# A change to a kernel

A Trainium2 kernel in raw Bass. Each change is traced through the code before it is run; then its result is given, and at the end why.

## The inputs

From the reference program:

~~~python
kernel_name = 'mk_adj_preln_d4_adj_512_a4b08d'
~~~

The reference program's inputs, by name, type and shape:

~~~text
x: float32 [2708, 512]
adj: float32 [2708, 2708]
L0_gnn_W: float32 [512, 512]
L0_gnn_a: float32 [1024, 1]
L0_gnn_wtrans: float32 [1024, 512]
L1_gnn_W: float32 [512, 512]
L1_gnn_a1: float32 [64, 8]
L1_gnn_a2: float32 [64, 8]
L1_gnn_a_ln: float32 [64]
L1_gnn_b_ln: float32 [64]
L2_gnn_W: float32 [512, 512]
L3_gnn_weight: float32 [512, 512]
L3_gnn_bias: float32 [512]
L3_gnn_node_w: float32 [512, 1]
L3_gnn_edge_w: float32 [512, 512]
~~~

## The kernel

This version passes the check below. Parts that the changes do not touch are left out, as marked.

~~~python
from contextlib import ExitStack
import concourse.bass as bass
from concourse import mybir
F32 = mybir.dt.float32
F16 = mybir.dt.float16
BF16 = mybir.dt.bfloat16
ALU = mybir.AluOpType
ACT = mybir.ActivationFunctionType
AXX = mybir.AxisListType.X
RMAX = bass.bass_isa.ReduceOp.max
RADD = bass.bass_isa.ReduceOp.add
P = 128
N = 2708
T = -(-N // P)
NP = T * P
LAST = N - (T - 1) * P
D = 512
KC = D // P
H = 8
# ... lines 20 to 27 left out
CHUNKS = [(0, 2), (2, 4), (6, 6), (12, 6), (18, 4)]
def free(t):
    return t + 1
def done(t):
    return t + 3
def ds(start, size):
    return bass.ds(start, size)
# ... lines 35 to 37 left out
class Kit:
    def __init__(self, nc, stack, prefix):
        self.nc, self.stack, self.prefix, self.semaphores = nc, stack, prefix, []
    def sb(self, name, shape, dt=F32):
        return self.stack.enter_context(self.nc.sbuf_tensor(f"{self.prefix}_{name}", [P] + list(shape), dt))
    def ps(self, name, shape, dt=F32):
        return self.stack.enter_context(self.nc.psum_tensor(f"{self.prefix}_{name}", [P] + list(shape), dt))
    def sems(self, names):
        made = [self.nc.alloc_semaphore(f"{self.prefix}_{n}") for n in names.split()]
# ... lines 47 to 51 left out
def flat(ap):
    return ap.rearrange("p o d -> p (o d)")
def tiles(ap):
    return ap.rearrange("(t p) d -> p t d", p=P)
def moments(dve, t, b, x_all, stats, mv, std, s, gate):
    if not isinstance(t, int) or t >= 2:
        wait_count(dve, s["nmr"], t - 1, gate)
    dve.bn_stats(stats[:, b, :], flat(x_all[:, ds(t, 1), :])).then_inc(s["stats"], 1)
    wait_count(dve, s["stats"], t + 1, gate)
    dve.bn_aggr(mv[:, b, :], stats[:, b, :]).then_inc(s["mv"], 1)
    wait_count(dve, s["mv"], t + 1, gate)
    dve.tensor_scalar(std[:, b:b + 1], mv[:, b, 1:2], 1e-5, None, ALU.add).then_inc(s["var"], 1)
def root(act, t, b, std, s):
    act.wait_ge(s["var"], t + 1)
    act.activation(std[:, b:b + 1], std[:, b:b + 1], ACT.Sqrt).then_inc(s["std"], 1)
def shift(dve, t, b, mv, std, rstd, nmr, h_ready, s, gate):
    if not isinstance(t, int) or t >= 2:
        wait_count(dve, h_ready, t - 1, gate)
    wait_count(dve, s["std"], t + 1, gate)
    dve.reciprocal(rstd[:, b:b + 1], std[:, b:b + 1]).then_inc(s["rstd"], 1)
    wait_count(dve, s["rstd"], t + 1, gate)
    dve.scalar_tensor_tensor(nmr[:, b:b + 1], mv[:, b, 0:1], -1.0, rstd[:, b:b + 1], ALU.mult, ALU.mult).then_inc(s["nmr"], 1)
def pipeline(eng, *stages, before=()):
    far = max(lead for lead, _ in stages)
    end = (T - far) // 2 * 2
    actions = {t: [act for at, act in before if at == t] for t, _ in before}
    def step(t):
        for lead, stage in stages:
            if 0 <= t + lead < T:
                stage(t + lead, (t + lead) % 2)
    for t in range(min(-far, *actions), 0) if actions else range(-far, 0):
        for action in actions.get(t, ()):
            action()
        step(t)
    cuts = sorted({0, end} | {t for t in actions if 0 <= t < end})
    for first, stop in zip(cuts, cuts[1:]):
        for action in actions.get(first, ()):
            action()
        with eng.Fori(first, stop - 1, 2) as t:
            for b in range(2):
                for lead, stage in stages:
                    stage(t + b + lead, (b + lead) % 2)
    for t in range(end, T):
        for action in actions.get(t, ()):
            action()
        step(t)
def split_weights(dve, w, w_hi, w_lo, s):
    dve.tensor_scalar(w_hi[:], w[:], WS, None, ALU.mult).then_inc(s["w_hi"], 1)
    dve.wait_ge(s["w_hi"], 1)
    dve.scalar_tensor_tensor(w_lo[:], w[:], WS, w_hi[:], ALU.mult, ALU.subtract).then_inc(s["w_lo"], 1)
def split_product(pe, out, a_hi, a_lo, b_hi, b_lo, columns):
    for k in range(KC):
        pe.matmul(out, a_hi[:, k, :], b_hi[:, k, columns], start=(k == 0), stop=False, skip_group_check=True)
        pe.matmul(out, a_hi[:, k, :], b_lo[:, k, columns], start=False, stop=False, skip_group_check=True)
        last = pe.matmul(out, a_lo[:, k, :], b_hi[:, k, columns], start=False, stop=(k == KC - 1), skip_group_check=True)
    return last
# ... lines 108 to 111 left out
class Chain:
# ... lines 113 to 123 left out
    def scale(self, out, a, s1, op0=ALU.mult, s2=None, op1=ALU.bypass):
# ... lines 125 to 134 left out
    def choose(self, out, small, is_small):
        self.pair(small, small, out, ALU.subtract)
        self.pair(small, small, is_small)
        self.pair(out, out, small, ALU.add)
# ... lines 139 to 165 left out
def answers(act, asked, answered, questions):
    for n, (out, function, of, scale) in enumerate(questions):
        act.wait_ge(asked, n + 1)
        act.activation(out, of, function, scale=scale).then_inc(answered, 1)
def setup(nc, dram, keep):
    with ExitStack() as stack:
        kit = Kit(nc, stack, "setup")
        (loaded, made) = kit.sems("loaded made")
        with nc.Block() as block:
            @block.sync
            def _(sp):
                sp.dma_start(keep["ident"][:], dram["ident"]).then_inc(loaded, 16)
                sp.wait_ge(loaded, 16)
            @block.vector
            def _(dve):
                dve.wait_ge(loaded, 16)
                dve.tensor_copy(keep["ident16"][:], keep["ident"][:]).then_inc(made, 1)
            @block.gpsimd
            def _(pool):
                pool.memset(keep["ones16"][:], 1.0).then_inc(made, 1)
                pool.wait_ge(made, 2)
        kit.close()
def prep0(nc, dram, keep):
# ... lines 189 to 195 stand in the diff
        wt, avec = kit.sb("wt", [KC, D]), kit.sb("avec", [KC, 2])
        stats, mv = kit.sb("stats", [2, 6]), kit.sb("mv", [2, 2])
# ... lines 198 to 219 stand in the diff
                    if c == 0:
                        sp.dma_start(wt[:], dram["w0t"].rearrange("(k p) n -> p k n", p=P)).then_inc(a_in, 16)
                        sp.dma_start(avec[:], dram["a0"]).then_inc(a_in, 16)
                    if c < 2:
                        sp.dma_start(w[:, :, c * D:(c + 1) * D],
                                     dram["wtr0"][c * D:(c + 1) * D, :].rearrange("(k p) n -> p k n", p=P)).then_inc(w_in, 16)
                sp.wait_ge(uvt_copied, 1)
                sp.dma_start(dram["rows"][0:2 * T, :], uvT[0:2 * T, :]).then_inc(rows_out, 16)
                sp.wait_ge(rows_out, 16)
            @block.scalar
            def _(act):
                def normalise(t, b):
# ... lines 232 to 242 stand in the diff
                act.sem_inc(tp_ready, 2)
                pipeline(act, (2, high), (4, lambda t, b: root(act, t, b, std, s)), (3, normalise), (0, finish))
            @block.tensor
            def _(pe):
                pe.wait_ge(a_in, 32)
                for m in range(KC):
                    for k in range(KC):
                        last = pe.matmul(small[:, 0, 2 * m:2 * m + 2], wt[:, k, m * P:(m + 1) * P], avec[:, k, :],
# ... lines 251 to 275 stand in the diff
                    last = pe.matmul(main[:, 0, of], ones32[:], zsum[:, of], start=True, stop=True, skip_group_check=True)
                last.then_inc(cs_ready, 1)
            @block.gpsimd
            def _(pool):
                pool.memset(ones32[:], 1.0)
                pool.memset(zsum[:], 0.0).then_inc(zero_made, 1)
                pool.wait_ge(zero_made, 1)
                def add(t, b):
                    wait_count(pool, z_lo_done, done(t), gate)
                    for n, part in enumerate((z_hi, z_lo)):
                        if n == 1 or not isinstance(t, int) or t > 0:
                            wait_count(pool, zsum_made, 2 * t + n, gate)
                        pool.tensor_tensor(zsum[:], zsum[:], flat(part[:, ds(t, 1), :]), ALU.add).then_inc(zsum_made, 1)
                add(0, 0)
                add(1, 1)
                with pool.Fori(2, T - 1, 2) as t:
                    for b in range(2):
                        add(t + b, b)
            @block.vector
            def _(dve):
                def weights():
                    dve.wait_ge(wa_made, 1)
                    dve.tensor_copy(w[:, :, 2 * D:NX], small[:, 0, 0:2 * KC].rearrange("p (m s) -> p m s", s=2)).then_inc(wa_copied, 1)
# ... lines 299 to 307 stand in the diff
                def low(t, b):
                    dve.wait_ge(z_hi_done, t + 1)
# ... lines 310 to 320 stand in the diff
def attention0(nc, dram, keep):
    with ExitStack() as stack:
        kit = Kit(nc, stack, "m0")
        HJ = T // 2
        at32 = kit.sb("at32", [2, HJ, BW])
        at16 = kit.sb("at16", [2, HJ, BW], F16)
        u_row, v_row, g_row = kit.sb("u_row", [2, BW]), kit.sb("v_row", [NP]), kit.sb("g_row", [2, 2, BW])
        HN = NP // 2
        a_rows, am, dropped = kit.sb("a_rows", [2, HN]), kit.sb("am", [2, HN], BF16), kit.sb("dropped", [HN], BF16)
        vx, top, sign = kit.sb("vx", [2, 2, 2]), kit.sb("top", [2, 2]), kit.sb("sign", [2, 2])
# ... lines 331 to 335 left out
        p_hi, p_lo = kit.sb("p_hi", [4, 2, BW], F16), kit.sb("p_lo", [4, 2, BW], F16)
# ... lines 337 to 340 left out
        acc = kit.ps("acc", [2, 2, D])
        rowsum = kit.ps("rowsum", [512])
        g_all = kit.ps("g_all", [4, P])
        z, cs = (keep["z_hi"], keep["z_lo"]), keep["cs0"]
        ones, iso, uv = keep["ones16"], keep["iso"], keep["uv"]
# ... lines 346 to 349 left out
        (rows_in, x_in, r_ready, sc_done, e_done, pm_done, hi_done, lo_done, p_done, acc_free, link,
         y_ready, ye_ready, yp_ready, x_ready, x_out, gate, neg_done, am_made, ext_done, ext_link, diag_made, g_made,
         g_ready, ones_made, v_made, dropped_made) = kit.sems(
            "rows_in x_in r_ready sc_done e_done pm_done hi_done lo_done p_done acc_free link "
            "y_ready ye_ready yp_ready x_ready x_out gate neg_done am_made ext_done ext_link diag_made g_made "
# ... lines 355 to 368 left out
        with nc.Block() as block:
            @block.sync
            def _(sp):
                for ring in (sc_done, neg_done, e_done, pm_done, hi_done, lo_done, ext_done):
                    sp.sem_inc(ring, 2)
# ... lines 374 to 377 left out
                for out in (*at16_out, x_out):
# ... lines 379 to 384 left out
                def load_mask(ib, half):
                    js = slice(half * HJ, (half + 1) * HJ)
# ... lines 387 to 389 left out
                def store_mask(ib, half):
                    js = slice(half * HJ, (half + 1) * HJ)
                    wait_count(sp, at16_ready[half], ib + 2, gate)
                    sp.dma_start(block_of(dram["at16"][:, :, js, :], ib), at16[:, half]).then_inc(at16_out[half], 16)
                def load_x(ib):
                    wait_count(sp, x_out, ib * 16 + 16, gate)
                    sp.dma_start(x[:], block_of(x_blocks("x0"), ib)).then_inc(x_in, 16)
                def store_x(ib):
                    wait_count(sp, x_ready, ib + 2, gate)
                    sp.dma_start(block_of(x_blocks("x1"), ib), x[:]).then_inc(x_out, 16)
# ... lines 400 to 427 left out
                sp.wait_ge(x_out, 16 * (IB + 1))
# ... lines 429 to 431 left out
            def _(pool):
                def convert(ib, half, part):
                    if part == 0:
                        pool.wait_ge(at16_out[half], ib * 16 + 16)
                        wait_count(pool, at_in[half], ib * 16 + 16, gate)
                    last = pool.tensor_copy(at16[:, half, part], at32[:, half, part])
                    if part == HJ - 1:
                        last.then_inc(at16_ready[half], 1)
                def finish(ib, piece):
                    q, half = divmod(piece % 4, 2)
                    of = slice(half * D // 2, (half + 1) * D // 2)
# ... lines 443 to 448 left out
                    if piece < 4:
                        pool.tensor_tensor(yp[:, q, of], yp[:, q, of], x[:, q, of], ALU.add).then_inc(yp_ready, 1)
                    else:
                        last = pool.tensor_tensor(x[:, q, of], yp[:, q, of], ym[:, q, of], ALU.add)
                        if piece == 7:
                            last.then_inc(x_ready, 1)
                def negative(ib, gb, j):
# ... lines 456 to 458 left out
                    wait_count(pool, e_done, free(ib * T + j), gate)
                    pool.tensor_tensor(sc[:, j % 2, 1, :], g_row[:, gb, 1, :], r[:, j % 2, :], ALU.subtract).then_inc(neg_done, 1)
# ... lines 461 to 473 left out
            def _(act):
                def relu(ib, gb, j):
                    wait_count(act, sc_done, free(ib * T + j), gate)
                    if j == 0:
                        act.wait_ge(u_in[gb], (ib - gb) * 8 + 16)
                    act.activation(r[:, j % 2, :], u_row[:, gb, :], ACT.Relu,
                                   bias=keep["v08"][:, j:j + 1], scale=0.8).then_inc(r_ready, 1)
                def exp(ib, j):
                    act.wait_ge(sc_done, done(ib * T + j))
                    act.wait_ge(pm_done, free(ib * T + j))
                    v = keep["v02"][:, j:j + 1]
                    act.activation(e[:, j % 2, 0], sc[:, j % 2, 0], ACT.Exp, bias=v)
                    act.wait_ge(neg_done, done(ib * T + j))
                    act.activation(e[:, j % 2, 1], sc[:, j % 2, 1], ACT.Exp, bias=negv[:, j:j + 1]).then_inc(e_done, 1)
                def high(ib, gb, j):
                    act.wait_ge(pm_done, done(ib * T + j))
                    act.wait_ge(p_done, ib * T + j + 1)
                    act.activation(p_hi[:, ring4(gb, j)], pm[:, j % 2], ACT.Copy).then_inc(hi_done, 1)
# ... lines 492 to 498 left out
                def mask_rows(ib, i):
                    c = ib * 4 + i
                    act.wait_ge(piece_in[i % 2], (c - i % 2) * 8 + 16)
                    act.wait_ge(ext_done, free(c))
                    act.activation(am[:, i % 2, :], a_rows[:, i % 2, :], ACT.Copy, scale=BIG, bias=-BIG).then_inc(am_made, 1)
# ... lines 504 to 508 left out
                def g_rows(ib, gb):
                    act.wait_ge(g_made, ib + 1)
                    act.activation(g_row[:, gb].rearrange("p s i -> p (s i)"), g_all[:].rearrange("p n i -> p (n i)"),
                                   ACT.Copy).then_inc(g_ready, 1)
# ... lines 513 to 539 left out
            def _(dve):
                def scores(ib, gb, j):
                    dve.wait_ge(r_ready, ib * T + j + 1)
                    dve.wait_ge(e_done, free(ib * T + j))
# ... lines 544 to 546 left out
                def mask(ib, j):
# ... lines 548 to 550 left out
                    dve.wait_ge(hi_done, free(ib * T + j))
                    dve.wait_ge(lo_done, free(ib * T + j))
# ... lines 553 to 558 left out
                def low(ib, gb, j):
# ... lines 560 to 605 left out
                def shifts(ib):
# ... lines 607 to 612 left out
                    of = ds(2 * ib, 2)
# ... lines 614 to 624 left out
                        last = dve.tensor_scalar(diag[:, n, :], keep["ident"][:], g[:, n // 2, n % 2:n % 2 + 1], None, ALU.mult)
# ... lines 626 to 697 left out
def prep1(nc, dram, keep):
    with ExitStack() as stack:
        kit = Kit(nc, stack, "p1")
        x_all, h = kit.sb("x_all", [T, D]), kit.sb("h", [2, D])
        hT_hi, hT_lo = kit.sb("hT_hi", [2, KC, P], F16), kit.sb("hT_lo", [2, KC, P], F16)
        NX = D + 2 * H
        w = kit.sb("w", [KC, NX])
        w_hi, w_lo = kit.sb("w_hi", [KC, NX], F16), kit.sb("w_lo", [KC, NX], F16)
# ... lines 706 to 708 left out
        stats, mv = kit.sb("stats", [2, 6]), kit.sb("mv", [2, 2])
        std, rstd, nmr = kit.sb("std", [2]), kit.sb("rstd", [2]), kit.sb("nmr", [2])
# ... lines 711 to 715 left out
        tp = kit.ps("tp", [2, KC, P])
        main = kit.ps("main", [2, D])
        small = kit.ps("small", [2, 256])
# ... lines 719 to 729 left out
        with nc.Block() as block:
# ... lines 731 to 758 left out
            def _(act):
                def normalise(t, b):
                    act.wait_ge(s["nmr"], t + 1)
                    act.wait_ge(tp_ready, free(t))
                    act.activation(h[:, b, :], flat(x_all[:, ds(t, 1), :]), ACT.Relu,
                                   bias=nmr[:, b:b + 1], scale=rstd[:, b:b + 1]).then_inc(h_ready, 1)
# ... lines 765 to 783 left out
                def transpose(t, b):
                    pe.wait_ge(h_ready, t + 1)
                    pe.wait_ge(lo_done, free(t))
                    for k in range(KC):
                        last = pe.transpose(tp[:, b, k, :], h[:, b, k * P:(k + 1) * P], keep["ident"][:])
                    last.then_inc(tp_ready, 1)
# ... lines 790 to 812 left out
            def _(dve):
# ... lines 814 to 844 left out
                def split(t, b):
                    dve.wait_ge(hi_ready, t + 1)
                    dve.tensor_tensor(hT_lo[:, b], tp[:, b], hT_hi[:, b], ALU.subtract).then_inc(lo_done, 1)
                def dots(t, b):
# ... lines 849 to 887 left out
YW = DH + 1
BLOCKS = [(2 * i, min(2, IB - 2 * i)) for i in range(-(-IB // 2))]
def attention1(nc, dram, keep):
    with ExitStack() as stack:
        kit = Kit(nc, stack, "m1")
        NB = len(BLOCKS)
        COMBINE_AT, DIVIDE_AT, SUM_AT = 6, 15, 17
        RB = 8
        ring = lambda b, n, j: ((b * NB + n) * T + j) % RB
# ... lines 897 to 905 left out
        lowp, both = kit.sb("lowp", [4, 2, YW]), kit.sb("both", [2, 4, 2, YW])
        num, part = kit.sb("num", [4, YW]), kit.sb("part", [4, YW])
# ... lines 908 to 942 left out
        with nc.Block() as block:
# ... lines 944 to 984 left out
            def _(pool):
# ... lines 986 to 990 left out
                def numerator(k, b, n):
# ... lines 992 to 994 left out
                    of = lambda f: f[:, ds(k, 1), t0:t0 + nt].rearrange("p o t -> p (o t)").unsqueeze(2).broadcast_to([P, nt, YW])
# ... lines 996 to 1035 left out
            def _(act):
                def split(k, b, n):
                    hi = y12[:, b, :, 0, 0, :] if n == 0 else y2[:, b, :, 0, :]
                    lo = y12[:, b, :, 1, 0, :] if n == 0 else y2[:, b, :, 1, :]
                    if n == 0:
                        act.wait_ge(head_done, free(k))
                    act.wait_ge(yf_made, 4 * k + 2 * n + 2)
                    act.activation(hi, yf[:], ACT.Copy).then_inc(yhi_made, 1)
                    if n == 1:
                        act.wait_ge(yhi_made, 2 * k + 2)
                        act.activation(y12[:, b, :, 0, 1, :], hi, ACT.Copy, scale=-1.0)
                    act.wait_ge(diff_made, 2 * k + n + 1)
                    if n == 1:
                        act.activation(y12[:, b, :, 1, 1, :], yf[:], ACT.Copy, scale=-LS)
                    act.activation(lo, yf[:], ACT.Copy, scale=LS).then_inc(ylo_made, 1)
                def low(k, n):
# ... lines 1052 to 1178 left out
def prep2(nc, dram, keep):
    with ExitStack() as stack:
        kit = Kit(nc, stack, "p2")
        x_all, h = kit.sb("x_all", [T, D]), kit.sb("h", [2, D])
        hT_hi, hT_lo = kit.sb("hT_hi", [2, KC, P], F16), kit.sb("hT_lo", [2, KC, P], F16)
        w = kit.sb("w", [KC, D])
        w_hi, w_lo = kit.sb("w_hi", [KC, D], F16), kit.sb("w_lo", [KC, D], F16)
        y, low, el = kit.sb("y", [2, 6, D]), kit.sb("low", [6, D]), kit.sb("el", [6, D])
        aln, bln = kit.sb("aln", [DH]), kit.sb("bln", [DH])
        stats, mv = kit.sb("stats", [2, 6]), kit.sb("mv", [2, 2])
        std, rstd, nmr = kit.sb("std", [2]), kit.sb("rstd", [2]), kit.sb("nmr", [2])
# ... lines 1190 to 1192 left out
        tp = kit.ps("tp", [2, KC, P])
        main = kit.ps("main", [2, D])
        xs_hi, xs_lo, gcol = keep["xs_hi"], keep["xs_lo"], keep["gcol"]
        x_in = kit.sems(" ".join(f"x_in{c}" for c in range(len(CHUNKS))))
        x_out = kit.sems(" ".join(f"x_out{c}" for c in range(len(CHUNKS))))
# ... lines 1198 to 1209 left out
        with nc.Block() as block:
# ... lines 1211 to 1245 left out
            def _(act):
# ... lines 1247 to 1250 left out
                def normalise(t, b):
# ... lines 1252 to 1254 left out
                    act.activation(h[:, b, :], flat(x_all[:, ds(t, 1), :]), ACT.Relu,
                                   bias=nmr[:, b:b + 1], scale=rstd[:, b:b + 1]).then_inc(h_ready, 1)
# ... lines 1257 to 1262 left out
                def finish(t, b):
# ... lines 1264 to 1266 left out
                    act.activation(sq[:, b, 1, :], main[:, b, :], ACT.Square, scale=1 / WS).then_inc(msq_made, 1)
                act.sem_inc(tp_ready, 2)
                pipeline(act, (2, high), (4, lambda t, b: root(act, t, b, std, s)), (3, normalise), (0, finish),
                         before=[(-4 if c == 1 else t0 - 8, lambda c=c: exp(c)) for c, (t0, n) in enumerate(CHUNKS)] +
                                [(t0, lambda c=c: act.wait_ge(x_out[c], 16)) for c, (t0, n) in enumerate(CHUNKS)])
# ... lines 1272 to 1278 left out
                for c in LOW_BY_ACT:
                    t0, n = CHUNKS[c]
                    act.wait_ge(diff_made, t0 + n)
                    act.activation(xs_lo[:, t0:t0 + n, :], x_all[:, t0:t0 + n, :], ACT.Copy, scale=LS).then_inc(used, 1)
                act.wait_ge(g_made, 1)
                act.activation(gcol[:, :, 1], ga, ACT.Copy, scale=LS).then_inc(used, 1)
            @block.tensor
            def _(pe):
                def transpose(t, b):
                    pe.wait_ge(h_ready, t + 1)
                    pe.wait_ge(lo_done, free(t))
                    for k in range(KC):
                        last = pe.transpose(tp[:, b, k, :], h[:, b, k * P:(k + 1) * P], keep["ident"][:])
                    last.then_inc(tp_ready, 1)
                def products(t, b):
                    pe.wait_ge(lo_done, done(t))
                    pe.wait_ge(msq_made, free(t))
                    split_product(pe, main[:, b, :], hT_hi[:, b], hT_lo[:, b], w_hi, w_lo, slice(0, D)).then_inc(prod_done, 1)
                pipeline(pe, (2, transpose), (1, products),
                         before=[(-1, lambda: pe.wait_ge(s["w_lo"], 1))])
            @block.vector
            def _(dve):
                def weights():
                    dve.wait_ge(w_in, 16)
                    split_weights(dve, w, w_hi, w_lo, s)
                def elu(c):
                    t0, n = CHUNKS[c]
                    yc, xc = y[:, c % 2, 0:n, :], x_all[:, t0:t0 + n, :]
                    dve.wait_ge(y_made, c + 1)
                    dve.tensor_scalar(low[:, 0:n, :], yc, 0.0, None, ALU.min).then_inc(low_made, 1)
# ... lines 1309 to 1313 left out
                def residual(c):
                    t0, n = CHUNKS[c]
                    xc = x_all[:, t0:t0 + n, :]
                    dve.wait_ge(sum_made, c + 1)
                    dve.wait_ge(el_made, c + 1)
                    dve.tensor_tensor(xc, xc, el[:, 0:n, :], ALU.add).then_inc(x_made, 1)
                    dve.wait_ge(x_made, c + 1)
                def split(t, b):
                    dve.wait_ge(hi_ready, t + 1)
                    dve.tensor_tensor(hT_lo[:, b], tp[:, b], hT_hi[:, b], ALU.subtract).then_inc(lo_done, 1)
                    dve.wait_ge(hsq_made, t + 1)
                    dve.tensor_reduce(ssq[:, 0, ds(t, 1)], sq[:, b, 0, :], AXX, ALU.add).then_inc(hss_done, 1)
# ... lines 1326 to 1328 left out
                pipeline(dve, (2, split), (5, lambda t, b: moments(dve, t, b, x_all, stats, mv, std, s, gate)),
                         (4, lambda t, b: shift(dve, t, b, mv, std, rstd, nmr, h_ready, s, gate)), (0, finish),
                         before=[(-4, weights)] + [(-3 if c == 1 else t0 - 6, lambda c=c: residual(c)) for c, (t0, n) in enumerate(CHUNKS)] +
                                [(-4 if c == 1 else t0 - 8, lambda c=c: elu(c)) for c, (t0, n) in enumerate(CHUNKS)])
# ... lines 1333 to 1356 left out
                ch.pair(ga, ga, gcol[:, :, 0], ALU.subtract)
                dve.sem_inc(g_made, 1)
                dve.memset(gcol[:, :, 2], 1.0).then_inc(used, 1)
                def difference(t, b):
                    dve.wait_ge(hi_made, t + 1)
                    dve.scalar_tensor_tensor(flat(x_all[:, ds(t, 1), :]), flat(x_all[:, ds(t, 1), :]), co[:, ds(t, 1)],
                                             flat(xs_hi[:, ds(t, 1), :]), ALU.mult, ALU.subtract).then_inc(diff_made, 1)
                loop_tiles(dve, difference)
                for c, (t0, n) in enumerate(CHUNKS):
                    if c not in LOW_BY_ACT:
                        dve.wait_ge(diff_made, t0 + n)
                        dve.tensor_scalar(xs_lo[:, t0:t0 + n, :], x_all[:, t0:t0 + n, :], LS, None, ALU.mult).then_inc(used, 1)
        kit.close()
def midpoint2(nc, dram, keep):
    with ExitStack() as stack:
        kit = Kit(nc, stack, "m2")
        HJ = T // 2
        at = kit.sb("at", [2, HJ, BW], F16)
# ... lines 1375 to 1377 left out
        hi = kit.ps("hi", [2, D])
        lo = kit.ps("lo", [2, D])
        small = kit.ps("small", [2, 512])
        xs_hi, xs_lo, gcol, factor = keep["xs_hi"], keep["xs_lo"], keep["gcol"], keep["factor"]
        at_in, r_out = kit.sems("at_in0 at_in1"), kit.sems("r_out0 r_out1")
        (prod_done, half_used, low_made, nom_made, sm_made, acc_free, nsq_made, rel_made, rsq_made, ss_done, link, asked,
         answered, gate) = kit.sems(
            "prod_done half_used low_made nom_made sm_made acc_free nsq_made rel_made rsq_made ss_done link asked "
# ... lines 1386 to 1391 left out
        with nc.Block() as block:
            @block.sync
            def _(sp):
                for ring in (acc_free, nom_made, rsq_made, ss_done):
                    sp.sem_inc(ring, 2)
# ... lines 1397 to 1419 left out
            def _(pe):
                def tile(ib, q):
                    pe.wait_ge(acc_free, free(2 * ib + q))
                    for j in range(T):
# ... lines 1424 to 1429 left out
                        last = pe.matmul(small[:, q, 0:3], a, gcol[:, j, :], **ends)
                        if j == HJ - 1 and q == 1:
                            last.then_inc(half_used, 1)
                        if j == T - 1:
                            last.then_inc(prod_done, 1)
                            if q == 1:
                                pe.wait_ge(prod_done, 2 * ib + 2)
# ... lines 1437 to 1439 left out
            def _(act):
                def tile(ib, q):
                    t = 2 * ib + q
                    act.wait_ge(prod_done, t + 1)
                    act.wait_ge(nom_made, free(t))
                    act.activation(lowp[:, q, :], lo[:, q, :], ACT.Copy, scale=1 / LS).then_inc(low_made, 1)
                    act.wait_ge(nom_made, done(t))
                    act.wait_ge(ss_done, free(t))
# ... lines 1448 to 1454 left out
            def _(dve):
                def tile(ib, q):
                    t = 2 * ib + q
                    dve.wait_ge(prod_done, t + 1)
                    dve.tensor_copy(sm[:, :, ds(t, 1)], small[:, q, 0:3].unsqueeze(2)).then_inc(sm_made, 1)
                    dve.wait_ge(low_made, t + 1)
                    dve.wait_ge(rsq_made, free(t))
# ... lines 1462 to 1492 left out
                ch.invert(nn, nn)
                ch.pair(un, un, nn)
                ch.pair(un, un, rr)
                ch.tanh(th, un, t1, t2, ee)
                ch.scale(rr, rr, 1e-30, ALU.max)
                ch.invert(rr, rr)
                ch.pair(factor[:], th, rr)
        kit.close()
def prep3(nc, dram, keep):
# ... lines 1502 to 1508 stand in the diff
        r = kit.sb("r", [6, D])
        stats, mv = kit.sb("stats", [2, 6]), kit.sb("mv", [2, 2])
# ... lines 1511 to 1517 stand in the diff
        s_hi, s_lo, e_hi, e_lo, node = (keep[n] for n in ("s_hi", "s_lo", "e_hi", "e_lo", "node"))
# ... lines 1519 to 1534 stand in the diff
                    if c >= 1:
                        sp.wait_ge(x_made, c)
                    sp.dma_start(r[:, 0:n, :], r_t[:, t0:t0 + n, :]).then_inc(r_in, 16)
                    if c == 0:
                        sp.dma_start(w[:], dram["w3"].rearrange("(k p) n -> p k n", p=P)).then_inc(w_in, 16)
                        sp.dma_start(valid[:], dram["valid"]).then_inc(v_in, 16)
                for c, (t0, n) in enumerate(CHUNKS):
                    sp.wait_ge(x_made, c + 1)
                    sp.dma_start(tiles(dram["x3"])[:, t0:t0 + n, :], x_all[:, t0:t0 + n, :]).then_inc(x_out, 16)
                sp.wait_ge(x_out, 16 * len(CHUNKS))
            @block.gpsimd
            def _(pool):
                pool.wait_ge(m_made, 1)
                pool.partition_all_reduce(gmall, gm, P, RMAX).then_inc(m_all, 1)
                pool.wait_ge(answered, 1)
                pool.partition_all_reduce(gzall, gz, P, RADD).then_inc(z_all, 1)
            @block.scalar
            def _(act):
                def normalise(t, b):
# ... lines 1554 to 1564 stand in the diff
                    act.activation(e_hi[:, :, ds(t * P, P)], edge[:, b], ACT.Copy, scale=1 / WS).then_inc(e_hi_made, 1)
                act.sem_inc(tp_ready, 2)
                pipeline(act, (2, high), (4, lambda t, b: root(act, t, b, std, s)), (3, normalise), (0, finish))
                act.wait_ge(asked, 1)
                act.activation(ne[:], nl[:], ACT.Exp, accum_out=gz).then_inc(answered, 1)
# ... lines 1570 to 1593 stand in the diff
            def _(dve):
                def weights():
                    dve.wait_ge(w_in, 16)
                    split_weights(dve, w, w_hi, w_lo, s)
                def residual(c):
                    t0, n = CHUNKS[c]
                    dve.wait_ge(x_in[c], 16)
                    dve.wait_ge(r_in, 16 * (c + 1))
                    for t in range(n):
                        last = dve.scalar_tensor_tensor(x_all[:, t0 + t, :], r[:, t, :], keep["factor"][:, t0 + t:t0 + t + 1],
# ... lines 1604 to 1612 stand in the diff
                def low(t, b):
                    dve.wait_ge(s_hi_made, t + 1)
                    dve.scalar_tensor_tensor(flat(s_lo[:, ds(t, 1), :]), main[:, b, :], 1 / WS, flat(s_hi[:, ds(t, 1), :]),
                                             ALU.mult, ALU.subtract).then_inc(s_lo_done, 1)
                    dve.wait_ge(e_hi_made, t + 1)
# ... lines 1618 to 1625 stand in the diff
                ch = Chain(dve, link, asked, answered)
                ch.scale(valid[:], valid[:], BIG, ALU.mult, -BIG, ALU.add)
                ch.pair(nl[:], nl[:], valid[:], ALU.add)
                dve.tensor_reduce(gm, nl[:], AXX, ALU.max).then_inc(m_made, 1)
                dve.wait_ge(m_all, 1)
                ch.scale(nl[:], nl[:], gmall, ALU.subtract)
                ch.ask()
                dve.wait_ge(z_all, 1)
                ch.invert(gzall, gzall)
                ch.scale(nl[:], keep["iso"][:], -1.0, ALU.mult, 1.0, ALU.add)
                ch.fused(node[:], ne[:], gzall, nl[:], ALU.mult, ALU.mult)
        kit.close()
def attention3(nc, dram, keep):
    with ExitStack() as stack:
        kit = Kit(nc, stack, "m3")
# ... lines 1641 to 1645 left out
        w_hi, w_lo = kit.sb("w_hi", [NP], F16), kit.sb("w_lo", [NP], F16)
        wT_hi, wT_lo = kit.sb("wT_hi", [T, P], F16), kit.sb("wT_lo", [T, P], F16)
        mx, nm, rs, co = kit.sb("mx", [2, len(EC)]), kit.sb("nm", [2, 1]), kit.sb("rs", [2, 1]), kit.sb("co", [2, 1])
        x, o, bias = kit.sb("x", [2, D]), kit.sb("o", [2, D]), kit.sb("bias", [D])
        sc = kit.ps("sc", [4, 512])
        tw = kit.ps("tw", [2, 8, P], F16)
        acc = kit.ps("acc", [2, D])
        s_hi, s_lo, e_hi, e_lo, node = (keep[n] for n in ("s_hi", "s_lo", "e_hi", "e_lo", "node"))
        a_in, x_in, out_done = kit.sems("a_in0 a_in1"), kit.sems("x_in0 x_in1"), kit.sems("out_done0 out_done1")
# ... lines 1655 to 1660 left out
        bank = lambda b, c: (NE * b + c) % 4
        with nc.Block() as block:
            @block.sync
            def _(sp):
                for ring in (am_made, max_made, acc_used, out_made, lo_made):
                    sp.sem_inc(ring, 2)
# ... lines 1667 to 1669 left out
                sp.dma_start(bias[:], dram["bias3"].broadcast_to([P, D])).then_inc(bias_in, 16)
                def load_mask(t, b):
                    wait_count(sp, am_made, free(t), gate)
                    sp.dma_start(a[:, b, :], dram["adj"].rearrange("(t p) n -> t p n", p=P)[ds(t, 1)].rearrange(
                        "o p n -> p (o n)")).then_inc(a_in[b], 16)
# ... lines 1675 to 1701 left out
            def _(pe):
                def chunk(t, b, c):
                    n0, n = EC[c]
                    pe.wait_ge(sc_used, t * NE + c + 1)
                    for k in range(KC):
                        for i, (l, r) in enumerate(((e_hi, e_hi), (e_hi, e_lo), (e_lo, e_hi))):
# ... lines 1708 to 1710 left out
                def transposes(t, g):
# ... lines 1712 to 1714 left out
                    for part, half, made, moved in ((w_hi, 0, t_hi, wt_hi), (w_lo, 1, t_lo, wt_lo)):
                        if not (isinstance(t, int) and t == 0 and g == 0):
                            pe.wait_ge(moved, t * NG + g)
                        for j in range(nj):
                            last = pe.transpose(tw[:, half, j, :], part[:, (j0 + j) * P:(j0 + j + 1) * P], keep["ident16"][:])
                        last.then_inc(made, 1)
                def products(t, b):
                    pe.wait_ge(acc_used, free(t))
                    for g, (j0, nj) in enumerate(GROUPS):
# ... lines 1724 to 1746 left out
            def _(dve):
                dve.wait_ge(bias_in, 16)
                def chunk_max(t, b, c):
                    n0, n = EC[c]
                    if c == 0:
                        dve.wait_ge(am_made, done(t))
                        dve.wait_ge(lo_made, free(t))
# ... lines 1754 to 1759 left out
                def low(t, b):
                    dve.wait_ge(hi_made, t + 1)
                    dve.tensor_tensor(w_lo[:], em[:, b, :], w_hi[:], ALU.subtract).then_inc(lo_made, 1)
# ... lines 1763 to 1768 left out
                def finish(t, b):
# ... lines 1770 to 1775 left out
                    dve.wait_ge(out_made, free(t))
                    dve.scalar_tensor_tensor(o[:, b, :], acc[:, b, :], co[:, b, :], bias[:], ALU.mult, ALU.add).then_inc(acc_used, 1)
                def step(t, b, first=False):
                    low(t, b)
# ... lines 1780 to 1793 left out
                low(T - 1, 1)
# ... lines 1795 to 1799 left out
            def _(act):
                def mask(t, b):
                    act.wait_ge(a_in[b], (t - b) * 8 + 16)
                    act.wait_ge(max_made, free(t))
                    act.activation(am[:, b, :], a[:, b, :], ACT.Copy, scale=BIG, bias=-BIG).then_inc(am_made, 1)
                def softmax(t, b):
                    act.wait_ge(max_made, done(t))
                    act.activation(em[:, b, :], em[:, b, :], ACT.Exp, bias=nm[:, b, :], accum_out=rs[:, b, :]).then_inc(exp_made, 1)
# ... lines 1808 to 1811 left out
                    act.activation(w_hi[:], em[:, b, :], ACT.Copy).then_inc(hi_made, 1)
                def move(t, b):
                    for g, (j0, nj) in enumerate(GROUPS):
# ... lines 1815 to 1817 left out
                        act.activation(wT_hi[:, j0:j0 + nj, :], tw[:, 0, 0:nj, :], ACT.Copy).then_inc(wt_hi, 1)
# ... lines 1819 to 1838 left out
        kit = Kit(nc, stack, "keep")
        keep = {"ident": kit.sb("ident", [P]), "ident16": kit.sb("ident16", [P], F16),
                "ones16": kit.sb("ones16", [P], F16), "iso": kit.sb("iso", [T]), "factor": kit.sb("factor", [T])}
# ... lines 1842 to 1845 left out
                     "uv": kit.sb("uv", [2, T]), "cs0": kit.sb("cs0", [2 * D]),
# ... lines 1847 to 1904 left out
~~~

## The check

Each version is built for the chip and then run in the instruction-level simulator with its race detector on. The run must end, and the outputs must be finite and agree with the reference within bounds. A version can fail by a data race, a semaphore race, a deadlock, NaN or inf, wrong values, a read of memory that it has not written, or a refusal by the build. The simulator fills memory that was never written with NaN and refuses most reads of bytes that still belong to an earlier tile. The race detector takes semaphore waits and drains, with what follows from them, as order. Queue order serves between TensorE's matmuls and transposes, except in the row-tile case below; on another engine it does not order a compute instruction's write after an earlier compute instruction's read, whatever the distance. It also counts as data races, when nothing orders them, two engines on one PSUM bank and 32-partition quadrant, reads included; two matmuls from different row tiles of one tiling mode into one bank and quadrant; and two Pool instructions in which different Q7 cores both read or both write the same 16 partitions, the cores being counted from each operand's start partition. A wait on an engine's compute instruction covers its earlier compute instructions. Most reads of SBUF or PSUM bytes last written under another tensor's name are refused, padding included.

## Change 1, to the kernel above

~~~diff
--- before.py
+++ after.py
@@ -189,7 +189,8 @@
     with ExitStack() as stack:
         kit = Kit(nc, stack, "p0")
         x_all, h = kit.sb("x_all", [T, D]), kit.sb("h", [2, D])
-        hT_hi, hT_lo = kit.sb("hT_hi", [2, KC, P], F16), kit.sb("hT_lo", [2, KC, P], F16)
+        h_hi, h_lo = kit.sb("h_hi", [2, D], F16), kit.sb("h_lo", [2, D], F16)
+        hT = kit.sb("hT", [2, 2, KC, P], F16)
         NX = 2 * D + 2
         w = kit.sb("w", [KC, NX])
         w_hi, w_lo = kit.sb("w_hi", [KC, NX], F16), kit.sb("w_lo", [KC, NX], F16)
@@ -198,22 +199,23 @@
         std, rstd, nmr = kit.sb("std", [2]), kit.sb("rstd", [2]), kit.sb("nmr", [2])
         uvT = kit.sb("uvT", [P])
         zsum, ones32 = kit.sb("zsum", [2 * D]), kit.sb("ones32", [P])
-        tp = kit.ps("tp", [2, KC, P])
+        tp = kit.ps("tp", [2, 2, KC, P], F16)
         main = kit.ps("main", [2, 2 * D])
         small = kit.ps("small", [2, 256])
+        tail = main[:, 1, 0:P]
         z_hi, z_lo, uv, cs = keep["z_hi"], keep["z_lo"], keep["uv"], keep["cs0"]
         x_in = kit.sems(" ".join(f"x_in{c}" for c in range(len(CHUNKS))))
         s = dict(zip("stats mv var std rstd nmr w_hi w_lo".split(),
                      kit.sems("stats mv var std rstd nmr w_hi w_lo")))
-        (w_in, gate, a_in, wa_made, wa_copied, h_ready, tp_ready, hi_ready, lo_done, prod_done, z_hi_done,
+        (w_in, gate, rest_made, a_in, wa_made, wa_copied, h_ready, tp_ready, hi_ready, prod_done, z_hi_done,
          z_lo_done, uv_done, uvt_ready, uvt_copied, cs_ready, rows_out, used, zsum_made, zero_made) = kit.sems(
-            "w_in gate a_in wa_made wa_copied h_ready tp_ready hi_ready lo_done prod_done z_hi_done "
+            "w_in gate rest_made a_in wa_made wa_copied h_ready tp_ready hi_ready prod_done z_hi_done "
             "z_lo_done uv_done uvt_ready uvt_copied cs_ready rows_out used zsum_made zero_made")
         x_t = tiles(dram["x0"])
         with nc.Block() as block:
             @block.sync
             def _(sp):
-                for ring in (lo_done, prod_done, z_lo_done, uv_done):
+                for ring in (hi_ready, prod_done, z_lo_done, uv_done):
                     sp.sem_inc(ring, 2)
                 for c, (t0, n) in enumerate(CHUNKS):
                     sp.dma_start(x_all[:, t0:t0 + n, :], x_t[:, t0:t0 + n, :]).then_inc(x_in[c], 16)
@@ -232,11 +234,13 @@
                     act.wait_ge(s["nmr"], t + 1)
                     act.wait_ge(tp_ready, free(t))
                     act.activation(h[:, b, :], flat(x_all[:, ds(t, 1), :]), ACT.Relu,
+                                   bias=nmr[:, b:b + 1], scale=rstd[:, b:b + 1])
+                    act.activation(h_hi[:, b, :], flat(x_all[:, ds(t, 1), :]), ACT.Relu,
                                    bias=nmr[:, b:b + 1], scale=rstd[:, b:b + 1]).then_inc(h_ready, 1)
                 def high(t, b):
                     act.wait_ge(tp_ready, done(t))
                     act.wait_ge(prod_done, free(t))
-                    act.activation(hT_hi[:, b], tp[:, b], ACT.Copy).then_inc(hi_ready, 1)
+                    act.activation(hT[:, b], tp[:, b], ACT.Copy).then_inc(hi_ready, 1)
                 def finish(t, b):
                     act.wait_ge(prod_done, done(t))
                     act.activation(flat(z_hi[:, ds(t, 1), :]), main[:, b, :], ACT.Copy, scale=1 / WS).then_inc(z_hi_done, 1)
@@ -251,25 +255,26 @@
                                          start=(k == 0), stop=(k == KC - 1))
                 last.then_inc(wa_made, 1)
                 def transpose(t, b):
-                    pe.wait_ge(h_ready, t + 1)
-                    pe.wait_ge(lo_done, free(t))
-                    for k in range(KC):
-                        last = pe.transpose(tp[:, b, k, :], h[:, b, k * P:(k + 1) * P], keep["ident"][:])
+                    pe.wait_ge(rest_made, t + 1)
+                    pe.wait_ge(hi_ready, free(t))
+                    for i, part in enumerate((h_hi, h_lo)):
+                        for k in range(KC):
+                            last = pe.transpose(tp[:, b, i, k, :], part[:, b, k * P:(k + 1) * P], keep["ident16"][:])
                     last.then_inc(tp_ready, 1)
                 def products(t, b):
-                    pe.wait_ge(hi_ready, t + 1)
-                    pe.wait_ge(lo_done, done(t))
+                    pe.wait_ge(hi_ready, done(t))
                     pe.wait_ge(z_lo_done, free(t))
                     for half in range(2):
                         cols = slice(half * D, (half + 1) * D)
-                        split_product(pe, main[:, b, cols], hT_hi[:, b], hT_lo[:, b], w_hi, w_lo, cols)
+                        split_product(pe, main[:, b, cols], hT[:, b, 0], hT[:, b, 1], w_hi, w_lo, cols)
                     pe.wait_ge(uv_done, done(t - 1))
-                    last = split_product(pe, small[:, b, 0:2], hT_hi[:, b], hT_lo[:, b], w_hi, w_lo, slice(2 * D, NX))
+                    last = split_product(pe, small[:, b, 0:2], hT[:, b, 0], hT[:, b, 1], w_hi, w_lo, slice(2 * D, NX))
                     last.then_inc(prod_done, 1)
                 pipeline(pe, (2, transpose), (1, products),
                          before=[(-1, lambda: pe.wait_ge(s["w_lo"], 1))])
                 pe.wait_ge(uv_done, done(T - 1))
-                pe.transpose(tp[0:2 * T, 0, 0, :], uv[:].rearrange("p s t -> p (s t)"), keep["ident"][:]).then_inc(uvt_ready, 1)
+                pe.wait_ge(z_lo_done, done(T - 1))
+                pe.transpose(tail[0:2 * T, :], uv[:].rearrange("p s t -> p (s t)"), keep["ident"][:]).then_inc(uvt_ready, 1)
                 pe.wait_ge(zsum_made, 2 * T)
                 for half in range(2):
                     of = slice(half * D, (half + 1) * D)
@@ -299,9 +304,10 @@
                     dve.wait_ge(wa_copied, 1)
                     dve.wait_ge(w_in, 32)
                     split_weights(dve, w, w_hi, w_lo, s)
-                def split(t, b):
-                    dve.wait_ge(hi_ready, t + 1)
-                    dve.tensor_tensor(hT_lo[:, b], tp[:, b], hT_hi[:, b], ALU.subtract).then_inc(lo_done, 1)
+                def rest(t, b):
+                    dve.wait_ge(h_ready, t + 1)
+                    dve.wait_ge(tp_ready, free(t))
+                    dve.tensor_tensor(h_lo[:, b, :], h[:, b, :], h_hi[:, b, :], ALU.subtract).then_inc(rest_made, 1)
                 def dots(t, b):
                     dve.wait_ge(prod_done, done(t))
                     dve.tensor_scalar(uv[:, :, ds(t, 1)], small[:, b, 0:2].unsqueeze(2), 1 / WS, None, ALU.mult).then_inc(uv_done, 1)
@@ -310,11 +316,12 @@
                     dve.scalar_tensor_tensor(flat(z_lo[:, ds(t, 1), :]), main[:, b, :], 1 / WS, flat(z_hi[:, ds(t, 1), :]),
                                              ALU.mult, ALU.subtract).then_inc(z_lo_done, 1)
                 here = lambda c: dve.wait_ge(x_in[c], 16)
-                pipeline(dve, (0, dots), (2, split), (5, lambda t, b: moments(dve, t, b, x_all, stats, mv, std, s, gate)),
-                         (4, lambda t, b: shift(dve, t, b, mv, std, rstd, nmr, h_ready, s, gate)), (0, low),
+                pipeline(dve, (0, dots), (5, lambda t, b: moments(dve, t, b, x_all, stats, mv, std, s, gate)),
+                         (4, lambda t, b: shift(dve, t, b, mv, std, rstd, nmr, h_ready, s, gate)),
+                         (3, rest), (0, low),
                          before=[(-4, weights)] + [(t0 - 6, lambda c=c: here(c)) for c, (t0, n) in enumerate(CHUNKS)])
                 dve.wait_ge(uvt_ready, 1)
-                dve.tensor_copy(uvT[0:2 * T, :], tp[0:2 * T, 0, 0, :]).then_inc(uvt_copied, 1)
+                dve.tensor_copy(uvT[0:2 * T, :], tail[0:2 * T, :]).then_inc(uvt_copied, 1)
                 dve.wait_ge(cs_ready, 1)
                 dve.tensor_copy(cs[:], main[:, 0, :]).then_inc(used, 1)
         kit.close()
@@ -1502,7 +1509,8 @@
     with ExitStack() as stack:
         kit = Kit(nc, stack, "p3")
         x_all, h = kit.sb("x_all", [T, D]), kit.sb("h", [2, D])
-        hT_hi, hT_lo = kit.sb("hT_hi", [2, KC, P], F16), kit.sb("hT_lo", [2, KC, P], F16)
+        h_hi, h_lo = kit.sb("h_hi", [2, D], F16), kit.sb("h_lo", [2, D], F16)
+        hT = kit.sb("hT", [2, 2, KC, P], F16)
         NX = 2 * D + 1
         w = kit.sb("w", [KC, NX])
         w_hi, w_lo = kit.sb("w_hi", [KC, NX], F16), kit.sb("w_lo", [KC, NX], F16)
@@ -1511,7 +1519,7 @@
         std, rstd, nmr = kit.sb("std", [2]), kit.sb("rstd", [2]), kit.sb("nmr", [2])
         valid, nl, ne = kit.sb("valid", [T]), kit.sb("nl", [T]), kit.sb("ne", [T])
         one = kit.sb("one", [4, 1])
-        tp = kit.ps("tp", [2, KC, P])
+        tp = kit.ps("tp", [2, 2, KC, P], F16)
         main = kit.ps("main", [2, D])
         edge = kit.ps("edge", [2, KC, P])
         small = kit.ps("small", [2, 256])
@@ -1519,16 +1527,16 @@
         x_in = kit.sems(" ".join(f"x_in{c}" for c in range(len(CHUNKS))))
         s = dict(zip("stats mv var std rstd nmr w_hi w_lo".split(),
                      kit.sems("stats mv var std rstd nmr w_hi w_lo")))
-        (w_in, gate, r_in, v_in, x_made, x_out, h_ready, tp_ready, hi_ready, lo_done, prod_done, s_hi_made, s_lo_done,
+        (w_in, gate, rest_made, r_in, v_in, x_made, x_out, h_ready, tp_ready, hi_ready, prod_done, s_hi_made, s_lo_done,
          e_hi_made, e_lo_done, nl_done, link, asked, answered, m_made, m_all, z_all) = kit.sems(
-            "w_in gate r_in v_in x_made x_out h_ready tp_ready hi_ready lo_done prod_done s_hi_made s_lo_done "
+            "w_in gate rest_made r_in v_in x_made x_out h_ready tp_ready hi_ready prod_done s_hi_made s_lo_done "
             "e_hi_made e_lo_done nl_done link asked answered m_made m_all z_all")
         x_t, r_t = tiles(dram["x2"]), tiles(dram["part2"])
         gm, gmall, gz, gzall = (one[:, i, :] for i in range(4))
         with nc.Block() as block:
             @block.sync
             def _(sp):
-                for ring in (lo_done, prod_done, s_lo_done, e_lo_done, nl_done):
+                for ring in (hi_ready, prod_done, s_lo_done, e_lo_done, nl_done):
                     sp.sem_inc(ring, 2)
                 for c, (t0, n) in enumerate(CHUNKS):
                     sp.dma_start(x_all[:, t0:t0 + n, :], x_t[:, t0:t0 + n, :]).then_inc(x_in[c], 16)
@@ -1554,11 +1562,13 @@
                     act.wait_ge(s["nmr"], t + 1)
                     act.wait_ge(tp_ready, free(t))
                     act.activation(h[:, b, :], flat(x_all[:, ds(t, 1), :]), ACT.Relu,
+                                   bias=nmr[:, b:b + 1], scale=rstd[:, b:b + 1])
+                    act.activation(h_hi[:, b, :], flat(x_all[:, ds(t, 1), :]), ACT.Relu,
                                    bias=nmr[:, b:b + 1], scale=rstd[:, b:b + 1]).then_inc(h_ready, 1)
                 def high(t, b):
                     act.wait_ge(tp_ready, done(t))
                     act.wait_ge(prod_done, free(t))
-                    act.activation(hT_hi[:, b], tp[:, b], ACT.Copy).then_inc(hi_ready, 1)
+                    act.activation(hT[:, b], tp[:, b], ACT.Copy).then_inc(hi_ready, 1)
                 def finish(t, b):
                     act.wait_ge(prod_done, done(t))
                     act.activation(flat(s_hi[:, ds(t, 1), :]), main[:, b, :], ACT.Copy, scale=1 / WS).then_inc(s_hi_made, 1)
@@ -1570,24 +1580,25 @@
             @block.tensor
             def _(pe):
                 def transpose(t, b):
-                    pe.wait_ge(h_ready, t + 1)
-                    pe.wait_ge(lo_done, free(t))
-                    for k in range(KC):
-                        last = pe.transpose(tp[:, b, k, :], h[:, b, k * P:(k + 1) * P], keep["ident"][:])
+                    pe.wait_ge(rest_made, t + 1)
+                    pe.wait_ge(hi_ready, free(t))
+                    for i, part in enumerate((h_hi, h_lo)):
+                        for k in range(KC):
+                            last = pe.transpose(tp[:, b, i, k, :], part[:, b, k * P:(k + 1) * P], keep["ident16"][:])
                     last.then_inc(tp_ready, 1)
                 def products(t, b):
-                    pe.wait_ge(lo_done, done(t))
+                    pe.wait_ge(hi_ready, done(t))
                     pe.wait_ge(s_lo_done, free(t))
-                    split_product(pe, main[:, b, :], hT_hi[:, b], hT_lo[:, b], w_hi, w_lo, slice(0, D))
+                    split_product(pe, main[:, b, :], hT[:, b, 0], hT[:, b, 1], w_hi, w_lo, slice(0, D))
                     pe.wait_ge(e_lo_done, free(t))
                     for m in range(KC):
                         of = slice(D + m * P, D + (m + 1) * P)
                         for k in range(KC):
-                            for n, (a, b_) in enumerate(((w_hi, hT_hi), (w_lo, hT_hi), (w_hi, hT_lo))):
-                                pe.matmul(edge[:, b, m, :], a[:, k, of], b_[:, b, k, :], start=(m == 0 and k == 0 and n == 0),
+                            for n, (a, i) in enumerate(((w_hi, 0), (w_lo, 0), (w_hi, 1))):
+                                pe.matmul(edge[:, b, m, :], a[:, k, of], hT[:, b, i, k, :], start=(m == 0 and k == 0 and n == 0),
                                           stop=(k == KC - 1 and n == 2), skip_group_check=True)
                     pe.wait_ge(nl_done, done(t - 1))
-                    split_product(pe, small[:, b, 0:1], hT_hi[:, b], hT_lo[:, b], w_hi, w_lo, slice(2 * D, NX)).then_inc(prod_done, 1)
+                    split_product(pe, small[:, b, 0:1], hT[:, b, 0], hT[:, b, 1], w_hi, w_lo, slice(2 * D, NX)).then_inc(prod_done, 1)
                 pipeline(pe, (2, transpose), (1, products),
                          before=[(-1, lambda: pe.wait_ge(s["w_lo"], 1))])
             @block.vector
@@ -1604,9 +1615,10 @@
                                                         x_all[:, t0 + t, :], ALU.mult, ALU.add)
                     last.then_inc(x_made, 1)
                     dve.wait_ge(x_made, c + 1)
-                def split(t, b):
-                    dve.wait_ge(hi_ready, t + 1)
-                    dve.tensor_tensor(hT_lo[:, b], tp[:, b], hT_hi[:, b], ALU.subtract).then_inc(lo_done, 1)
+                def rest(t, b):
+                    dve.wait_ge(h_ready, t + 1)
+                    dve.wait_ge(tp_ready, free(t))
+                    dve.tensor_tensor(h_lo[:, b, :], h[:, b, :], h_hi[:, b, :], ALU.subtract).then_inc(rest_made, 1)
                 def dots(t, b):
                     dve.wait_ge(prod_done, done(t))
                     dve.tensor_scalar(nl[:, ds(t, 1)], small[:, b, 0:1], 1 / WS, None, ALU.mult).then_inc(nl_done, 1)
@@ -1618,8 +1630,9 @@
                     dve.scalar_tensor_tensor(e_lo[:, :, ds(t * P, P)], edge[:, b], 1 / WS, e_hi[:, :, ds(t * P, P)],
                                              ALU.mult, ALU.subtract).then_inc(e_lo_done, 1)
                 here = residual
-                pipeline(dve, (0, dots), (2, split), (5, lambda t, b: moments(dve, t, b, x_all, stats, mv, std, s, gate)),
-                         (4, lambda t, b: shift(dve, t, b, mv, std, rstd, nmr, h_ready, s, gate)), (0, low),
+                pipeline(dve, (0, dots), (5, lambda t, b: moments(dve, t, b, x_all, stats, mv, std, s, gate)),
+                         (4, lambda t, b: shift(dve, t, b, mv, std, rstd, nmr, h_ready, s, gate)),
+                         (3, rest), (0, low),
                          before=[(-4, weights)] + [(t0 - 6, lambda c=c: here(c)) for c, (t0, n) in enumerate(CHUNKS)])
                 dve.wait_ge(nl_done, done(T - 1))
                 dve.wait_ge(v_in, 16)
~~~

### Trace

1. The diff in order.
 - prep0 buffers: `hT_hi`/`hT_lo` become `h_hi`, `h_lo` [2, D] F16 and `hT` [2, 2, KC, P] F16. `tp` becomes [2, 2, KC, P] F16, and `tail = main[:, 1, 0:P]` is new.
 - prep0 semaphores: `lo_done` goes and `rest_made` comes. `hi_ready` takes the +2 from sync.
 - ScalarE: `normalise` gains a second Relu into `h_hi`, and `high` copies `tp[:, b]` to `hT[:, b]`.
 - TensorE: eight F16 transposes, waits on `rest_made` and `hi_ready`, and the final uv transpose goes into `tail`.
 - VectorE: `split` is replaced by `rest` at lead 3, and `uvT` is copied from `tail`.
 - prep3: the same without `tail`, and the edge product indexes `hT[:, b, i, k, :]`.

2. PSUM sizes. Old `tp` was 2·4·128·4 = 4096 B. New `tp` is 2·2·4·128·2 = 4096 B, two banks, with slot b filling exactly one 2048 B bank. With `main` at four banks and `small` at one, prep0 holds seven. prep3 holds 2+2+2+1 = 7. Nothing grows.

3. SBUF. `hT` is 4096 B, equal to the old pair; `h_hi` and `h_lo` add 4096 B. prep0's own tensors, in bytes: `x_all` 45056, `h` 4096, new pair 4096, `hT` 4096, `w` 16416, `w_hi`/`w_lo` 16416, `wt` 8192, `zsum` 4096, `uvT` and `ones32` 1024, small ones about 120: about 103608. The printed keep entries, taking `z_hi`/`z_lo` as F16 [T, 2D] (90112), come to about 95.6 kB. That is near 199200 against about 212992 usable. Part of the keep dictionary is left out, so the total is not exact, but the printed part leaves over 13 kB. prep3 is similar or smaller (`r` 12288 replaces `wt`, `zsum` and `uvT`).

4. Operand legality. `pe.transpose(tp[:, b, i, k, :], part[...], keep["ident16"][:])` has F16 input, F16 identity and F16 output. The Trainium skill's PSUM page has transposes write the input dtype, two 2-byte slots per word; each run here is 128 unit-step elements on a 4-byte boundary, so every element lands where addressed. `high` reads F16 from PSUM, and ScalarE reads any dtype there. `rest` has two SBUF inputs, both starting at partition 0, and writes SBUF. `ident16` is written in `setup` by VectorE before `pool.wait_ge(made, 2)`, within that block.

5. Does `rest` read complete data? `normalise` issues Relu to `h` without an increment, then Relu to `h_hi` with `.then_inc(h_ready, 1)`. The check states that a wait on an engine's compute instruction covers its earlier compute instructions, so `dve.wait_ge(h_ready, t + 1)` covers both writes. The two Relus do not depend on each other. `shift(t)` rewrites `nmr`/`rstd` after `h_ready` reaches t−1, hence after both readers of t−2.

6. Can `normalise(t)` overwrite `h[b]` or `h_hi[b]` while `rest(t-2)` still reads? It waits `tp_ready >= t+1`. The seed is 2, so this means t−1 transposes, through t−2. `transpose(t-2)` waited `rest_made >= t-1`, which is `rest(t-2)` complete. For t=2: `tp_ready` 3 needs transpose(0), which needs `rest_made` 1. For t=21: 22 needs transpose(19), which needs 20. The read of `h_hi` by TensorE is covered by the same increment.

7. `h_lo[b]`: `rest(t)` waits `tp_ready >= t+1`, so transposes through t−2 have read it; `transpose(t)` waits `rest_made >= t+1`. Both directions hold.

8. `tp` and `hT`. `transpose(t)` waits `hi_ready >= t+1`; with seed 2, high(t−2) has finished reading bank b. VectorE no longer reads `tp`, so dropping `lo_done` loses no reader. `high(t)` waits `tp_ready >= t+3` (transpose t done) and `prod_done >= t+1` (products t−2 done reading `hT[b]`). `products(t)` waits `hi_ready >= t+3`, which is high(t) itself. At t=10 these are 11, 13, 11 and 13.

9. Semaphore races on the moved seed. sync adds 2 to `hi_ready`; ScalarE adds per high. `transpose(0)` waits 1, which only the seed can meet, because high(0) waits for transpose(0). So the seed precedes every other increment. `tp_ready` is seeded by ScalarE before its pipeline; `rest(0)` waits `h_ready` first, which follows that seed. TensorE's first `tp_ready` increment follows `rest_made` 1, so it too follows the seed.

10. Could the new chain close a cycle? In step t, VectorE runs dots(t), moments(t+5), shift(t+4), rest(t+3), low(t); ScalarE runs high(t+2), root(t+4), normalise(t+3), finish(t); TensorE runs transpose(t+2), products(t+1).
 - shift(t+4) needs root(t+4), behind high(t+2), which needs transpose(t+2), which needs rest(t+2) from VectorE's step t−1.
 - rest(t+3) needs normalise(t+3), which needs shift(t+3) of step t−1 and transpose(t+1) of TensorE's step t−1.
 - products(t+1) needs dots(t), first in VectorE's step t, which needs products(t).
 - low(t) needs finish(t), after normalise(t+3).
 Every edge goes back a step or to an earlier place. Start: rest(0) runs in step −3, after shift(0) in step −4; transpose(0) is TensorE's first act after the weight matmuls. `weights` at −4 needs those matmuls, which need only `a_in`. End: the largest lead stays 5, so the loop ends at 16 and steps 16 to 21 unroll as before.

11. `tail`. T−1 = 21 has b=1, so `main[:, 1]` is last read by finish(21) and low(21). TensorE waits `z_lo_done >= 24`, seed 2 plus 22; low(21) waited `z_hi_done` 22, so both readers have ended. The transpose writes partitions 0 to 43 of bank 2, and VectorE copies those partitions after `uvt_ready`. The following sums write `main[:, 0]`, banks 0 and 1, so no bank is shared with that copy. The view stays under `main`'s name.

12. Values. `h_hi` rounds the same fp32 Relu result as `h`, and `h_lo` is `h - h_hi` in F16, as the old split did after the transpose. `split_product` gets [P, KC, P] views. In prep3 the triples (w_hi, 0), (w_lo, 0), (w_hi, 1) match the old ones, and the `start` condition is unchanged.

13. prep3 waits. `s_lo_done`, `e_lo_done` and `nl_done` stay; the `hi_ready` seed replaces `lo_done`, and no use of `lo_done` remains. `residual` runs at its old offsets and needs only DMAs, so step 10 holds.

14. Weighing: no fault followed from any step. The riskiest access is the rewrite of `h[b]` while VectorE may still read it, closed by `pe.wait_ge(rest_made, t + 1)` ahead of the `tp_ready` increment. What remains is the unprinted part of the SBUF total. The forecast is a pass.

Verdict before the run: it passes the check (chance of passing: 90 in 100).

### Result

The version passed the check.

## Why change 1 passed

A near version failed with a data race:

~~~text
PsumBankConflict: PSUM bank conflict (core 0): PE WRITE(p0_main) and the earlier Activation READ(p0_main) both use PSUM bank 4, partitions 0-31, and nothing orders them: the earlier instruction is Activation instruction #110 and engine PE is only synchronized with Activation instructions through #109.
Prior Instruction I-217 : ACT Activation wait:S[p0_prod_done]>=24 out=[dt.float16@keep0_z_hi_set+21504:[[22528, 128], [1, 1024]]] in=[dt.float32@p0_main_set+1024:[[2048, 128], [1, 1024]], 0, 0.015625, 0] func=ActivationFunctionType.Copy  update:S[p0_z_hi_done]++1
[cut]
~~~

From that version to this one:

~~~diff
--- before.py
+++ after.py
@@ -274,4 +274,5 @@
                          before=[(-1, lambda: pe.wait_ge(s["w_lo"], 1))])
                 pe.wait_ge(uv_done, done(T - 1))
+                pe.wait_ge(z_lo_done, done(T - 1))
                 pe.transpose(tail[0:2 * T, :], uv[:].rearrange("p s t -> p (s t)"), keep["ident"][:]).then_inc(uvt_ready, 1)
                 pe.wait_ge(zsum_made, 2 * T)
~~~

The riskiest spot is the new target of prep0's last transpose, `tail = main[:, 1, 0:P]`. `main[:, 1]` is also what `finish(21)` and `low(21)` read, on ScalarE and VectorE. The kernel before the change wrote this result into `tp`, so there it shared no bank with `main`.

`pe.wait_ge(uv_done, done(T - 1))` shows only that `dots(21)` ran. VectorE's pipeline lists `dots` before `low`, so it orders neither `low(21)` nor `finish(21)`. The added `pe.wait_ge(z_lo_done, done(T - 1))` waits for 24: the seed of 2 plus 22 completions. `low(21)` reads `z_hi` from `finish(21)`, so its completion also covers the ScalarE read.

Without that line the near version failed. The message names a PE write of `p0_main` against Activation #110, `wait:S[p0_prod_done]>=24`, in bank 4, with PE synchronized only through #109. That instruction writes `keep0_z_hi` at the last tile, so it is `finish(21)`. The PE write is likely the `tail` transpose, since the added wait sits directly before it.

The rule is the check's: two engines on one PSUM bank and quadrant without order. The Trainium skill's PSUM page states two engines on one bank and quadrant at once as a hardware error; a chip run is not run.

The trace in hindsight. The forecast was right, and step 11 decided it: it counted `z_lo_done` to 24 and tied `low(21)` to `finish(21)`, exactly the order whose absence the near version's message reports. Its bank numbers count within `main`; the message's bank 4 is the absolute one.

Step 10 is false in "the loop ends at 16 and steps 16 to 21 unroll": that holds for VectorE with its lead of 5. ScalarE's largest lead is 4, so its loop ends at 18, and TensorE's is 2, so 20. The dependence argument there does not rest on this.

The pass settles step 3's open SBUF total, which rested partly on left-out keep lines.

To carry over. When a result is moved into a PSUM buffer that other engines still read, check that the writer waits for the last reader on each engine; a semaphore raised by an earlier instruction in the same pipeline step does not cover the later reads.
